# A change to a kernel

A Trainium2 kernel in Tile for eight cores. Each change is traced through the code before it is run; then its result is given, and at the end why.

## The inputs

From the reference program:

~~~python
kernel_name = 'mk_prb_d1_jaxref_r2_11a9bf'
_drawn_inputs = setup_float32
def setup_float32(seed: int=0):
    np.random.seed(seed)
    _w = jnp.asarray
    def _L0_attn_setup():
        import jax, jax.numpy as jnp
        import numpy as np
        B, S, E = (2, 1024, 512)
        H, W_SIZE = (16, 128)
        D = E // H
        key = jax.random.key(0)
        ks = jax.random.split(key, 7)
        std = 1.0 / np.sqrt(E)
        return {'x': jax.random.normal(ks[0], (B, S, E), dtype=jnp.float32), 'Wq': jax.random.normal(ks[1], (E, E), dtype=jnp.float32) * std, 'bq': jax.random.normal(ks[2], (E,), dtype=jnp.float32) * std, 'Wk': jax.random.normal(ks[3], (E, E), dtype=jnp.float32) * std, 'bk': jax.random.normal(ks[4], (E,), dtype=jnp.float32) * std, 'Wv': jax.random.normal(ks[5], (E, E), dtype=jnp.float32) * std, 'bv': jax.random.normal(ks[6], (E,), dtype=jnp.float32) * std}
    _L0_attn_in = _L0_attn_setup()
    def _L0_ffn_setup():
        import math
        import jax, jax.numpy as jnp
        import numpy as np
        CAPACITY_FACTOR = 1.25
        key = jax.random.key(0)
        ks = jax.random.split(key, 5)
        B, S, H, F, E = (4, 2048, 512, 512, 32)
        scale_in = 1.0 / math.sqrt(H)
        scale_mid = 1.0 / math.sqrt(F)
        return {'x': jax.random.normal(ks[0], (B, S, H), dtype=jnp.float32), 'w_router': jax.random.normal(ks[1], (H, E), dtype=jnp.float32) * scale_in, 'w_gate': jax.random.normal(ks[2], (E, H, F), dtype=jnp.float32) * scale_in, 'w_up': jax.random.normal(ks[3], (E, H, F), dtype=jnp.float32) * scale_in, 'w_down': jax.random.normal(ks[4], (E, F, H), dtype=jnp.float32) * scale_mid}
    _L0_ffn_in = _L0_ffn_setup()
    _d = {'L0_attn_x': _L0_attn_in['x'], 'L0_attn_Wq': _L0_attn_in['Wq'], 'L0_attn_bq': _L0_attn_in['bq'], 'L0_attn_Wk': _L0_attn_in['Wk'], 'L0_attn_bk': _L0_attn_in['bk'], 'L0_attn_Wv': _L0_attn_in['Wv'], 'L0_attn_bv': _L0_attn_in['bv'], 'L0_ffn_w_router': _L0_ffn_in['w_router'], 'L0_ffn_w_gate': _L0_ffn_in['w_gate'], 'L0_ffn_w_up': _L0_ffn_in['w_up'], 'L0_ffn_w_down': _L0_ffn_in['w_down']}
    _x0 = _d['L0_attn_x']
    _d['L0_attn_x'] = jax.random.normal(jax.random.fold_in(jax.random.key(0), 1), (8, 1024, 512), dtype=_x0.dtype)
    del _x0
    return _d
def setup_float32(seed=0):
    import zlib
    import numpy as np
    out = dict(_drawn_inputs(seed))
    spreads = {}
    factors = {'L0_attn_Wq': 2.833, 'L0_attn_bq': 8.0, 'L0_attn_bk': 8.0, 'L0_attn_bv': 8.0}
    for name, (base, spread) in spreads.items():
        noise = np.random.default_rng([zlib.crc32(name.encode()), seed]).standard_normal(out[name].shape)
        drawn = base * np.exp(spread * noise) if base else spread * noise
        out[name] = jnp.asarray(drawn.astype(out[name].dtype))
    for name, factor in factors.items():
        out[name] = (out[name] * factor).astype(out[name].dtype)
    return out
def setup_inputs():
    return {k: jnp.asarray(v).astype(jnp.bfloat16) for k, v in setup_float32(0).items()}
~~~

## The kernel

This version passes the check below.

~~~python
from contextlib import ExitStack
import concourse.bass as bass
import concourse.tile as tile
from concourse import mybir
from concourse.kernels.custom_comms.operand import get_peer_info
from concourse.libnrt import ArmIdentity
from concourse.masks import make_identity
BF = mybir.dt.bfloat16
F32 = mybir.dt.float32
I32 = mybir.dt.int32
U32 = mybir.dt.uint32
ALU = mybir.AluOpType
ACTF = mybir.ActivationFunctionType
AX = mybir.AxisListType
P = 128
NB = 8
E = 512
H = 16
D = 32
NE = 32
EL = 4
C = 320
CR = 321
G8 = [list(range(8))]
SCALE = float(D) ** -0.5
CORES = {}
for _k in range(128):
    _a = ArmIdentity(_k, n=128)
    CORES[_a.logical] = _a.pa
def input_shard_spec():
    shard = ("core_a", "core_b", "hbm")
    return {
        "L0_ffn_w_gate": (shard, None, None),
        "L0_ffn_w_up": (shard, None, None),
        "L0_ffn_w_down": (shard, None, None),
    }
def kernel(tc, ins, outs):
    nc = tc.nc
    x = ins["L0_attn_x"]
    out = outs[0]
    xflat = x[:, :, :].rearrange("b s e -> (b s) e")
    oflat = out[:, :, :].rearrange("b s e -> (b s) e")
    pid_sp = nc.sync.partition_id()
    pid_v = nc.vector.partition_id()
    ctx = ExitStack()
    with ctx:
        const = ctx.enter_context(tc.tile_pool(name="const", bufs=1))
        big = ctx.enter_context(tc.tile_pool(name="big", bufs=1))
        work = ctx.enter_context(tc.tile_pool(name="work", bufs=2))
        ppool = ctx.enter_context(tc.tile_pool(name="pp", bufs=4))
        spsum = ctx.enter_context(tc.tile_pool(name="sps", bufs=2, space=bass.MemoryType.PSUM))
        mpsum = ctx.enter_context(tc.tile_pool(name="mps", bufs=4, space=bass.MemoryType.PSUM))
        def mm_tile(shape, dt=F32):
            return mpsum.tile(shape, dt, name="mm", tag="mm")
        man = ctx.enter_context(tc.manual_schedule(engines={mybir.EngineType.PE, mybir.EngineType.Activation,
                                                            mybir.EngineType.DVE, mybir.EngineType.Pool}))
        wr = const.tile([P, 4, NE], BF, name="wr")
        nc.scalar.dma_start(out=wr[:], in_=ins["L0_ffn_w_router"][:, :].rearrange("(t p) e -> p t e", p=P))
        xs = big.tile([P, NB, E], BF, name="xs")
        for i in range(4):
            nc.sync.dma_start(
                out=xs[:, 2 * i:2 * i + 2, :],
                in_=x[bass.ds(pid_sp, 1), i * 256:(i + 1) * 256, :].rearrange("o (n p) e -> p (o n) e", p=P),
            )
        wall = ppool.tile([P, 3, 4, E], BF, name="wall", tag="pt")
        for m, n in enumerate(("Wq", "Wk", "Wv")):
            nc.sync.dma_start(out=wall[:, m], in_=ins["L0_attn_" + n][:, :].rearrange("(t p) k -> p t k", p=P))
        braw = const.tile([16, 3, D], BF, name="braw")
        for m, n in enumerate(("bq", "bk", "bv")):
            nc.sync.dma_start(out=braw[:, m, :], in_=ins["L0_attn_" + n][:].rearrange("(c d) -> c d", d=D))
        arena = big.tile([P, 34816], BF, name="arena")
        wexp = arena[:, 0:24576].rearrange("p (e m t f) -> p e m t f", e=EL, m=3, t=4)
        xg = arena[:, 24576:29696].rearrange("p (g f) -> p g f", g=10)
        xgT = arena[:, 29696:34816].rearrange("p (t s) -> p t s", t=4)
        recv = arena[:, 18432:34816].rearrange("p (b r f) -> p b r f", b=4, r=8)
        lo_ref = arena[:, 12288:16384].rearrange("p (l c) -> p l c", c=64)
        oh = arena[:, 16384:20480].rearrange("p (l c) -> p l c", c=64)
        hi_ref = arena[:, 20480:21760].rearrange("p (a b c) -> p a b c", b=5, c=64)
        c_ref = arena[:, 21760:23040].rearrange("p (g c) -> p g c", c=64)
        eqh = arena[:, 23040:24320].rearrange("p (g c) -> p g c", c=64)
        pl = arena[:, 29696:32256].rearrange("p (k g c) -> p k g c", k=2, c=64)
        def load_experts(which, behind):
            for el, k in which:
                n = ("w_gate", "w_up", "w_down")[k]
                d = nc.sync.dma_start(out=wexp[:, el, k], in_=ins["L0_ffn_" + n][el, :, :].rearrange("(t p) f -> p t f", p=P))
                if behind is None:
                    continue
                tc.add_manual_dep(d.ins, behind.ins.name, mybir.DependencyInfo(mybir.DependencyClass.Sync, mybir.DependencyReason.DATA),
                                  reason="leave the queues to more urgent transfers")
        load_experts([(0, 0), (0, 1)], None)
        ident = const.tile([P, P], BF, name="ident")
        make_identity(nc, ident[:])
        ones = const.tile([P, P], BF, name="ones")
        nc.vector.memset(ones[:], 1.0)
        warm = const.tile([P, 1], F32, name="warm")
        nc.vector.memset(warm[:], 0.0)
        nc.scalar.activation(out=warm[:], in_=warm[:], func=ACTF.Exp)
        desc32 = const.tile([P, NE], F32, name="desc32")
        nc.gpsimd.iota(desc32[:], pattern=[[-1, NE]], base=NE, channel_multiplier=0, allow_small_or_imprecise_dtypes=True)
        i8 = const.tile([P, 8], F32, name="i8")
        nc.gpsimd.iota(i8[:], pattern=[[1, 8]], base=0, channel_multiplier=0, allow_small_or_imprecise_dtypes=True)
        mhalf = const.tile([P, NB], F32, name="mhalf")
        nc.gpsimd.memset(mhalf[:], -0.5)
        tri = const.tile([P, P], BF, name="tri")
        nc.gpsimd.affine_select(out=tri[:], in_=ones[:], pattern=[[1, P]], compare_op=ALU.is_gt, fill=0.0,
                                base=0, channel_multiplier=-1)
        iotap = const.tile([P, 1], F32, name="iotap")
        nc.gpsimd.iota(iotap[:], pattern=[[0, 1]], base=0, channel_multiplier=1, allow_small_or_imprecise_dtypes=True)
        nc.gpsimd.iota(lo_ref, pattern=[[1, 64], [0, 64]], base=0, channel_multiplier=0, allow_small_or_imprecise_dtypes=True)
        descb = const.tile([P, NE], BF, name="descb")
        nc.vector.tensor_copy(descb[:], desc32[:])
        identf = const.tile([P, P], F32, name="identf")
        nc.vector.tensor_copy(identf[:], ident[:])
        myc = const.tile([P, EL], F32, name="myc")
        nc.vector.tensor_copy(myc[:], desc32[:, bass.ds(pid_v * EL, EL)])
        slot0 = const.tile([P, 1], F32, name="slot0")
        nc.vector.tensor_scalar(out=slot0[:], in0=myc[:, 0:1], scalar1=512.0, scalar2=None, op0=ALU.mult)
        before = const.tile([P, 8], F32, name="before")
        nc.vector.tensor_copy(before[:, 0:1], i8[:, bass.ds(pid_v, 1)])
        nc.vector.tensor_scalar(out=before[:], in0=i8[:], scalar1=before[:, 0:1], scalar2=None, op0=ALU.is_lt)
        for _ in range(7):
            idle = mm_tile([P, 4, P])
            nc.tensor.matmul(idle[:], lhsT=ones[:], rhs=ones[:].unsqueeze(1).to_broadcast([P, 4, P]), start=True, stop=True)
        csum = mm_tile([P, NE])
        for kt in range(4):
            nc.tensor.matmul(csum[:], lhsT=ones[:], rhs=wr[:, kt, :], start=(kt == 0), stop=(kt == 3))
        wc = const.tile([P, 4, NE], F32, name="wc")
        csb = const.tile([P, NE], F32, name="csb")
        nc.vector.tensor_scalar(out=csb[:], in0=csum[:], scalar1=-1.0 / E, scalar2=None, op0=ALU.mult)
        nc.vector.tensor_tensor(out=wc[:], in0=wr[:], in1=csb[:].unsqueeze(1).to_broadcast([P, 4, NE]), op=ALU.add)
        whi = const.tile([P, 4, NE], BF, name="whi")
        nc.vector.tensor_copy(whi[:], wc[:])
        wlo = const.tile([P, 4, NE], BF, name="wlo")
        nc.vector.tensor_tensor(out=wlo[:], in0=wc[:], in1=whi[:], op=ALU.subtract)
        xT = ppool.tile([P, 4, NB * P], BF, name="xT", tag="pt")
        logit = big.tile([P, NB, NE], F32, name="logit")
        mx = big.tile([P, NB], F32, name="mx")
        m2 = big.tile([P, NB], F32, name="m2")
        t0 = big.tile([P, NB, NE], BF, name="t0")
        oneh = big.tile([P, NB, NE], BF, name="oneh")
        xn = big.tile([P, NB, E], BF, name="xn", tag="xn")
        xnT = big.tile([P, 4, NB * P], BF, name="xnT")
        st = big.tile([P, NB, 6], F32, name="st")
        mv = big.tile([P, NB, 2], F32, name="mv")
        rs = big.tile([P, NB], F32, name="rs")
        def raw_transposes(blk):
            pt = mm_tile([P, 4, P], BF)
            for kt in range(4):
                nc.tensor.transpose(pt[:, kt, :], xs[:, blk, kt * P:(kt + 1) * P], ident[:])
            nc.scalar.copy(xT[:, :, blk * P:(blk + 1) * P], pt[:])
        lg = spsum.tile([P, NB, NE], F32, name="lg", tag="sp")
        def route(blk):
            for kt in range(4):
                for w in (whi, wlo):
                    nc.tensor.matmul(lg[:, blk, :], lhsT=xT[:, kt, blk * P:(blk + 1) * P], rhs=w[:, kt, :],
                                     start=(kt == 0 and w is whi), stop=(kt == 3 and w is wlo))
        def choose():
            nc.vector.tensor_reduce(out=mx[:], in_=lg[:], axis=AX.X, op=ALU.max)
            nc.vector.tensor_tensor(out=t0[:], in0=lg[:], in1=mx[:].unsqueeze(2).to_broadcast([P, NB, NE]), op=ALU.is_equal)
            nc.vector.tensor_tensor(out=t0[:], in0=t0[:], in1=descb[:].unsqueeze(1).to_broadcast([P, NB, NE]), op=ALU.mult)
            nc.vector.tensor_reduce(out=m2[:], in_=t0[:], axis=AX.X, op=ALU.max)
            nc.vector.tensor_tensor(out=oneh[:], in0=t0[:], in1=m2[:].unsqueeze(2).to_broadcast([P, NB, NE]), op=ALU.is_equal)
        def rstd(dst, var, n):
            nc.gpsimd.tensor_scalar(out=dst, in0=var, scalar1=1e-5, scalar2=None, op0=ALU.add)
            nc.gpsimd.tensor_tensor(out=dst, in0=dst, in1=mhalf[:, 0:n], op=ALU.pow)
        def normalise(b):
            nc.vector.tensor_scalar(out=xn[:, b, :], in0=xs[:, b, :], scalar1=mv[:, b, 0:1], scalar2=rs[:, b:b + 1],
                                    op0=ALU.subtract, op1=ALU.mult)
        def xn_transposes(b, eng):
            pt = mm_tile([P, 4, P], BF)
            for kt in range(4):
                nc.tensor.transpose(pt[:, kt, :], xn[:, b, kt * P:(kt + 1) * P], ident[:])
            eng(xnT[:, :, b * P:(b + 1) * P], pt[:])
        wT = ppool.tile([P, 3, 4, E], BF, name="wT", tag="pt")
        vT = ppool.tile([P, 4, NB * P], BF, name="vT", tag="pt")
        def w_transposes(m, kt, eng):
            pt = mm_tile([P, 4, P], BF)
            for et in range(4):
                nc.tensor.transpose(pt[:, et, :], wall[:, m, et, kt * P:(kt + 1) * P], ident[:])
            eng(wT[:, m, kt, :], pt[:].rearrange("p a b -> p (a b)"))
        act_copy, dve_copy = nc.scalar.copy, nc.vector.tensor_copy
        raw_transposes(0)
        raw_transposes(1)
        for i in range(1, 4):
            raw_transposes(2 * i)
            route(2 * i - 2)
            raw_transposes(2 * i + 1)
            route(2 * i - 1)
        route(6)
        route(7)
        for b in range(NB):
            nc.vector.bn_stats(st[:, b, :], xs[:, b, :])
            if b:
                nc.vector.bn_aggr(mv[:, b - 1, :], st[:, b - 1, :])
            if b == 4:
                rstd(rs[:, 0:4], mv[:, 0:4, 1], 4)
            if b == 6:
                rstd(rs[:, 4:6], mv[:, 4:6, 1], 2)
        nc.vector.bn_aggr(mv[:, 7, :], st[:, 7, :])
        rstd(rs[:, 6:8], mv[:, 6:8, 1], 2)
        nc.gpsimd.iota(hi_ref, pattern=[[8, 4], [1, 5], [0, 64]], base=0, channel_multiplier=0, allow_small_or_imprecise_dtypes=True)
        nc.gpsimd.iota(c_ref, pattern=[[0, 20], [1, 64]], base=0, channel_multiplier=0, allow_small_or_imprecise_dtypes=True)
        w_transposes(0, 0, act_copy)
        w_transposes(0, 1, act_copy)
        for b in range(8):
            normalise(b)
        for b in range(4):
            xn_transposes(b, act_copy)
        w_transposes(0, 2, dve_copy)
        w_transposes(0, 3, dve_copy)
        for b in range(4, 6):
            xn_transposes(b, act_copy)
        for b in range(6, 8):
            xn_transposes(b, dve_copy)
        bias16 = const.tile([P, 3, 16], F32, name="bias16")
        brep = const.tile([16, 3, 4, D], BF, name="brep")
        nc.gpsimd.tensor_copy(brep[:], braw[:].unsqueeze(2).to_broadcast([16, 3, 4, D]))
        bp = mm_tile([P, 3, 16], BF)
        for m in range(3):
            nc.tensor.transpose(bp[:, m, :], brep[:, m].rearrange("c j d -> c (j d)"), ident[0:16, 0:16])
        nc.scalar.copy(bias16[:], bp[:])
        nc.scalar.copy(logit[:], lg[:])
        comb = const.tile([104, 2, 10], F32, name="comb")
        nc.gpsimd.memset(comb[:], 0.0)
        for r0 in (0, 64):
            for k, w in ((0, 128.0), (20, 1.0)):
                nc.gpsimd.affine_select(out=comb[:], in_=comb[:], pattern=[[-1, 2], [-2, 10]], compare_op=ALU.not_equal, fill=w,
                                        base=-(r0 + k), channel_multiplier=1)
        qT = big.tile([P, 4, NB * P], BF, name="qT")
        kT = big.tile([P, 4, NB * P], BF, name="kT")
        xv = xnT[:].rearrange("p k (q j t) -> p k q j t", q=4, j=4)
        def project(m, dst, c0):
            dv = dst[:].rearrange("p q (t c) -> p c q t", c=16)
            pt = mm_tile([P, 2, 4, 64])
            for c2 in range(2):
                for kt in range(4):
                    for j in range(4):
                        nc.tensor.matmul(pt[32 * j:32 * j + 32, c2, :, :],
                                         lhsT=wT[:, m, kt, (c0 + c2) * D:(c0 + c2 + 1) * D],
                                         rhs=xv[:, kt, :, j, :], start=(kt == 0), stop=(kt == 3))
            for c2 in range(2):
                c = c0 + c2
                nc.scalar.activation(out=dv[:, c], in_=pt[:, c2], func=ACTF.Identity, bias=bias16[:, m, c:c + 1])
        units = [(0, qT, c0) for c0 in range(0, 16, 2)] + [(1, kT, c0) for c0 in range(0, 16, 2)] + [(2, vT, c0) for c0 in range(0, 16, 2)]
        def qk(n):
            for _ in range(n):
                if units:
                    project(*units.pop(0))
        choose()
        qk(1)
        w_transposes(1, 0, act_copy)
        w_transposes(1, 1, act_copy)
        ct = mm_tile([NB, P])
        nc.tensor.transpose(ct[:], m2[:], identf[:])
        cn = mm_tile([NB, NE])
        for b in range(NB):
            nc.tensor.matmul(cn[:], lhsT=ones[:, 0:NB], rhs=oneh[:, b, :], start=(b == 0), stop=(b == NB - 1))
        pay = big.tile([NB, P + NE], F32, name="pay")
        nc.vector.tensor_copy(pay[:, 0:P], ct[:])
        paid = nc.vector.tensor_copy(pay[:, P:P + NE], cn[:])
        rec = big.tile([NB, 8, P + NE], F32, name="rec")
        with tc.collective(replica_groups=G8, shared_outs=[rec[:]], sems=1, stream="r") as cc:
            (rs0,) = cc.sems
            cc.remote_dma_broadcast_einops(rec[:], pay[:], remote_sem=rs0, repeat="R p f -> S p R f")
            cc.wait_inc(rs0, 16, acquire=[rec[:]])
        load_experts([(0, 2), (1, 0), (1, 1), (1, 2)], paid)
        qk(1)
        w_transposes(1, 2, act_copy)
        w_transposes(1, 3, act_copy)
        qk(1)
        selcol = const.tile([P, NB, 40], BF, name="selcol")
        nc.gpsimd.memset(selcol[:], 0.0)
        for r0 in (0, 32):
            nc.gpsimd.affine_select(out=selcol[:], in_=selcol[:], pattern=[[1, NB], [-1, 40]], compare_op=ALU.not_equal, fill=1.0,
                                    base=r0, channel_multiplier=0)
        far8 = const.tile([40, 3, NB], F32, name="far8")
        far = const.tile([40, NB, P], BF, name="far")
        stk = const.tile([40, 2, 8 * (D + 1)], BF, name="stk")
        hi40 = const.tile([40, 2, 8 * (D + 1)], BF, name="hi40")
        v1 = big.tile([P, NB, H, D + 1], BF, name="v1")
        nc.gpsimd.memset(far8[:], 0.0)
        nc.gpsimd.memset(stk[:], 0.0)
        for r0 in (0, 32):
            nc.gpsimd.iota(far8[r0:r0 + 8, 0, :], pattern=[[1, NB]], base=0, channel_multiplier=-1, allow_small_or_imprecise_dtypes=True)
            fr = far8[r0:r0 + 8]
            nc.gpsimd.tensor_tensor(out=fr[:, 1], in0=fr[:, 0], in1=fr[:, 0], op=ALU.mult)
            nc.gpsimd.tensor_scalar(out=fr[:, 2], in0=fr[:, 1], scalar1=1.5, scalar2=None, op0=ALU.is_ge)
        nc.gpsimd.memset(v1[:, :, :, D:D + 1], 1.0)
        tks = big.tile([104, 64], F32, name="tks")
        nc.vector.memset(tks[:], 0.0)
        cps = mm_tile([P, 64])
        for c in range(8):
            nc.tensor.transpose(cps[:, c * 8:(c + 1) * 8], rec[:, c, 0:P], identf[0:NB, 0:NB])
        eqm = big.tile([P, 64, EL], BF, name="eqm")
        nc.vector.tensor_tensor(out=eqm[:], in0=cps[:].unsqueeze(2).to_broadcast([P, 64, EL]),
                                in1=myc[:].unsqueeze(1).to_broadcast([P, 64, EL]), op=ALU.is_equal)
        qk(1)
        tot = mm_tile([64, EL])
        for el in range(EL):
            nc.tensor.matmul(tot[:, el:el + 1], lhsT=eqm[:, :, el], rhs=ones[:, 0:1], start=True, stop=True)
        slb = big.tile([P, 64], F32, name="slb")
        nc.vector.tensor_scalar(out=slb[:], in0=cps[:], scalar1=-512.0, scalar2=slot0[:, 0:1], op0=ALU.mult, op1=ALU.add)
        totm = big.tile([64, 64, EL], BF, name="totm")
        nc.vector.tensor_tensor(out=totm[:], in0=tri[0:64, 0:64].unsqueeze(2).to_broadcast([64, 64, EL]),
                                in1=tot[:].unsqueeze(1).to_broadcast([64, 64, EL]), op=ALU.mult)
        qk(1)
        pos = mm_tile([P, 64, EL])
        nc.tensor.matmul(pos[:], lhsT=tri[:], rhs=eqm[:], start=True, stop=False)
        nc.tensor.matmul(pos[:], lhsT=ones[0:64, :], rhs=totm[:], start=False, stop=True)
        selp = big.tile([P, NB, NE], F32, name="selp")
        posm = selp[:].rearrange("p b (c e) -> p (b c) e", e=EL)
        nc.vector.scalar_tensor_tensor(out=posm, in0=pos[:], scalar=511.0, in1=eqm[:], op0=ALU.min, op1=ALU.mult)
        red = big.tile([P, 64], F32, name="red")
        nc.vector.tensor_reduce(out=red[:], in_=posm, axis=AX.X, op=ALU.add)
        sli = big.tile([P, 64], I32, name="sli")
        nc.vector.tensor_tensor(out=sli[:], in0=red[:], in1=slb[:], op=ALU.add)
        hii = big.tile([P, 64], I32, name="hii")
        nc.vector.tensor_scalar(out=hii[:], in0=sli[:], scalar1=6, scalar2=None, op0=ALU.logical_shift_right)
        hif = big.tile([P, 64], BF, name="hif")
        nc.vector.tensor_copy(hif[:], hii[:])
        nc.vector.tensor_tensor(out=eqh, in0=hif[:].unsqueeze(1).to_broadcast([P, 20, 64]),
                                in1=hi_ref.rearrange("p a b c -> p (a b) c"), op=ALU.is_equal)
        qk(1)
        nc.scalar.activation(out=pl[:, 1], in_=eqh, func=ACTF.Copy, scale=iotap[:, 0:1])
        loi = big.tile([P, 64], I32, name="loi")
        nc.vector.tensor_scalar(out=loi[:], in0=sli[:], scalar1=63, scalar2=None, op0=ALU.bitwise_and)
        lof = big.tile([P, 64], BF, name="lof")
        nc.vector.tensor_copy(lof[:], loi[:])
        nc.vector.tensor_tensor(out=pl[:, 0], in0=eqh, in1=c_ref, op=ALU.mult)
        for c0 in range(0, 64, 16):
            nc.vector.tensor_tensor(out=oh[:, :, c0:c0 + 16], in0=lof[:, c0:c0 + 16].unsqueeze(1).to_broadcast([P, 64, 16]),
                                    in1=lo_ref[:, :, c0:c0 + 16], op=ALU.is_equal)
        plv = pl.rearrange("p k g c -> p (k g) c")
        tk = mm_tile([104, 64])
        for k in range(0, 64, 2):
            if k % 32 == 0:
                qk(3 if k == 0 else 1)
            for o in range(2):
                nc.tensor.matmul(tk[64 * o:64 * o + 40], lhsT=plv[:, :, k + o], rhs=oh[:, :, k + o], start=(k == 0), stop=(k == 62))
        qk(1)
        nc.vector.tensor_copy(tks[0:40], tk[0:40])
        nc.vector.tensor_copy(tks[64:104], tk[64:104])
        ti = mm_tile([P, 10])
        for o in range(2):
            nc.tensor.matmul(ti[64 * o:64 * o + 64, :], lhsT=tks[:], rhs=comb[:, o, :], start=True, stop=True)
        idx = big.tile([P, 10], U32, name="idx")
        nc.vector.tensor_copy(idx[:], ti[:])
        onesf = const.tile([1, P], F32, name="onesf")
        nc.vector.memset(onesf[:], 1.0)
        cb = big.tile([1, 8, NE], F32, name="cb")
        cbs = big.tile([1, NE], F32, name="cbs")
        bmys = big.tile([P, 1, NE], F32, name="bmys")
        gpos = big.tile([P, NB], F32, name="gpos")
        yrow = big.tile([P, NB], U32, name="yrow")
        gs = big.tile([P, NB], F32, name="gs")
        gate = big.tile([P, NB], F32, name="gate")
        def result_rows():
            nc.vector.tensor_tensor(out=cb[:], in0=rec[0:1, :, P:P + NE], in1=before[0:1, :].unsqueeze(2).to_broadcast([1, 8, NE]), op=ALU.mult)
            nc.vector.tensor_reduce(out=cbs[:], in_=cb[:].rearrange("p c e -> p e c"), axis=AX.X, op=ALU.add)
            bmy = mm_tile([P, NE])
            nc.tensor.matmul(bmy[:], lhsT=onesf[:], rhs=cbs[:], start=True, stop=True)
            nc.vector.tensor_copy(bmys[:, 0], bmy[:])
            pc = mm_tile([P, NB, NE])
            for b in range(NB - 1):
                nc.tensor.matmul(pc[:, b + 1:NB, :], lhsT=ones[:],
                                 rhs=oneh[:, b:b + 1, :].to_broadcast([P, NB - 1 - b, NE]),
                                 start=(b == 0), stop=False, skip_group_check=True)
            nc.tensor.matmul(pc[:], lhsT=tri[:], rhs=oneh[:], start=False, stop=True, skip_group_check=True)
            nc.vector.tensor_tensor(out=selp[:], in0=pc[:], in1=bmys[:].to_broadcast([P, NB, NE]), op=ALU.add)
        def result_rows2():
            nc.vector.tensor_tensor(out=selp[:], in0=selp[:], in1=oneh[:], op=ALU.mult)
            nc.vector.tensor_reduce(out=gpos[:], in_=selp[:], axis=AX.X, op=ALU.add)
            nc.vector.tensor_scalar(out=gpos[:], in0=gpos[:], scalar1=float(C), scalar2=float(CR * NE), op0=ALU.min, op1=ALU.add)
            nc.vector.scalar_tensor_tensor(out=yrow[:], in0=m2[:], scalar=-float(CR), in1=gpos[:], op0=ALU.mult, op1=ALU.add)
            ex = selp
            nc.vector.tensor_tensor(out=ex[:], in0=logit[:], in1=mx[:].unsqueeze(2).to_broadcast([P, NB, NE]), op=ALU.subtract)
            nc.vector.tensor_tensor(out=ex[:], in0=ex[:], in1=rs[:].unsqueeze(2).to_broadcast([P, NB, NE]), op=ALU.mult)
            nc.scalar.activation(out=ex[:], in_=ex[:], func=ACTF.Exp)
            nc.vector.tensor_reduce(out=gs[:], in_=ex[:], axis=AX.X, op=ALU.add)
            nc.vector.reciprocal(gate[:], gs[:])
        stm = big.tile([P, 10, 6], F32, name="stm")
        mvm = big.tile([P, 10, 2], F32, name="mvm")
        rsm = big.tile([P, 10], F32, name="rsm")
        def gather(g0, g1):
            for g in range(g0, g1):
                last = nc.gpsimd.indirect_dma_start(out=xg[:, g, :], out_offset=None, in_=xflat,
                                                    in_offset=bass.IndirectOffsetOnAxis(ap=idx[:, g:g + 1], axis=0))
            return last
        def row_stats(g0, g1):
            for g in range(g0, g1):
                nc.vector.bn_stats(stm[:, g, :], xg[:, g, :])
                last = nc.vector.bn_aggr(mvm[:, g, :], stm[:, g, :])
            rstd(rsm[:, g0:g1], mvm[:, g0:g1, 1], g1 - g0)
            return last
        def row_norm(g0, g1):
            res = []
            for g in range(g0, g1):
                xq = work.tile([P, E], BF, name="xq", bufs=3)
                nc.vector.tensor_scalar(out=xq[:], in0=xg[:, g, :], scalar1=mvm[:, g, 0:1], scalar2=rsm[:, g:g + 1],
                                        op0=ALU.subtract, op1=ALU.mult)
                res.append((g, xq))
            return res
        def row_transposes(rows):
            for g, xq in rows:
                pt = mm_tile([P, 4, P], BF)
                for kt in range(4):
                    nc.tensor.transpose(pt[:, kt, :], xq[:, kt * P:(kt + 1) * P], ident[:])
                nc.vector.tensor_copy(xgT[:, :, g * P:(g + 1) * P], pt[:])
        gather(0, 6)
        qk(1)
        w_transposes(2, 0, act_copy)
        result_rows()
        qk(1)
        w_transposes(2, 1, act_copy)
        row_stats(0, 3)
        later = gather(6, 10)
        qk(1)
        w_transposes(2, 2, act_copy)
        qk(1)
        w_transposes(2, 3, act_copy)
        load_experts([(2, 0), (2, 1), (2, 2), (3, 0), (3, 1), (3, 2)], later)
        for b in range(NB):
            nc.gpsimd.tensor_tensor(out=xs[:, b, :], in0=xs[:, b, :], in1=xn[:, b, :], op=ALU.add)
        rsum = logit[:, 0:4, :].rearrange("p a (b c d e) -> p (a b) c d e", b=2, c=2, e=1)
        base = xs
        pts = {}
        def far_sums():
            for hh in range(2):
                vs = mm_tile([40, 8 * (D + 1)])
                for jb in range(NB):
                    nc.tensor.matmul(vs[:], lhsT=selcol[:, jb, :], rhs=v1[:, jb, hh * 8:(hh + 1) * 8, :],
                                     start=(jb == 0), stop=(jb == NB - 1))
                nc.vector.tensor_copy(hi40[:, hh, :], vs[:])
                nc.vector.tensor_copy(stk[0:8, hh, :], hi40[0:8, hh, :])
                nc.vector.tensor_tensor(out=stk[32:40, hh, :], in0=vs[32:40, :], in1=hi40[32:40, hh, :], op=ALU.subtract)
        def p_tile(jb):
            if 3 <= jb < 6:
                return arena[:, (jb - 3) * 6144:(jb - 2) * 6144].rearrange("p (h i) -> p h i", h=H)
            t = ppool.tile([P, H, 3 * P], BF, name="pt", tag="pt")
            return t[:]
        def s_pair(jb, q):
            i0 = max(jb - 1, 0)
            n = (min(jb + 2, NB) - i0) * P
            if q == 0:
                pts[jb] = p_tile(jb)
            pt = pts[jb]
            sps = [spsum.tile([P, 2, 512], F32, name="sp", tag="sp") for _ in range(2)]
            for r in range(4):
                nc.tensor.matmul(sps[r // 2][:, r % 2, 0:n], lhsT=kT[r * D:(r + 1) * D, q, jb * P:(jb + 1) * P],
                                 rhs=qT[r * D:(r + 1) * D, q, i0 * P:i0 * P + n], start=True, stop=True)
            c0 = (i0 - jb + 1) * P
            for u in range(2):
                h = 4 * q + 2 * u
                nc.scalar.activation(out=pt[:, h:h + 2, c0:c0 + n], in_=sps[u][:, :, 0:n], func=ACTF.Exp, scale=SCALE)
            if q % 2:
                hs = slice(4 * q - 4, 4 * q + 4)
                if jb > 0:
                    nc.gpsimd.affine_select(out=pt[:, hs, 0:P], in_=pt[:, hs, 0:P], pattern=[[0, 8], [1, P]],
                                            compare_op=ALU.is_gt, fill=1.0, base=0, channel_multiplier=-1)
                if jb < NB - 1:
                    nc.gpsimd.affine_select(out=pt[:, hs, 2 * P:3 * P], in_=pt[:, hs, 2 * P:3 * P], pattern=[[0, 8], [-1, P]],
                                            compare_op=ALU.is_ge, fill=1.0, base=0, channel_multiplier=1)
        def pv(ib):
            at = work.tile([P, 2, 8, D], BF, name="at")
            for hh in range(2):
                po = mm_tile([P, 8, D + 1])
                nc.tensor.matmul(po[:], lhsT=far[:, ib, :], rhs=stk[:, hh, :], start=True, stop=False, skip_group_check=True)
                for hl in range(8):
                    h = hh * 8 + hl
                    for kb in range(max(ib - 1, 0), min(ib + 2, NB)):
                        cc0 = (ib - kb + 1) * P
                        nc.tensor.matmul(po[:, hl, :], lhsT=pts[kb][:, h, cc0:cc0 + P], rhs=v1[:, kb, h, :],
                                         start=False, stop=(hl == 7 and kb == min(ib + 1, NB - 1)), skip_group_check=True)
                ri = rsum[:, ib, hh]
                nc.vector.reciprocal(ri, po[:, :, D:D + 1])
                nc.vector.tensor_tensor(out=at[:, hh], in0=po[:, :, 0:D], in1=ri.to_broadcast([P, 8, D]), op=ALU.mult)
                if hh:
                    nc.vector.tensor_tensor(out=base[:, ib, :], in0=at[:].rearrange("p a h d -> p (a h d)"), in1=base[:, ib, :], op=ALU.add)
                s_some()
        s_todo = [(jb, q) for jb in range(NB) for q in range(4)]
        def s_some(n=1):
            for _ in range(n):
                if s_todo:
                    s_pair(*s_todo.pop(0))
        ybuf = nc.dram_tensor("ybuf", [8, EL, CR, E], BF)
        rows = row_norm(0, 3)
        result_rows2()
        qk(4)
        row_transposes(rows)
        row_stats(3, 5)
        v1_todo = list(range(NB))
        def v1_some(n=1):
            for _ in range(n):
                if v1_todo and not units:
                    jb = v1_todo.pop(0)
                    pt = mm_tile([P, 4, P], BF)
                    for q in range(4):
                        nc.tensor.transpose(pt[:, q, :], vT[:, q, jb * P:(jb + 1) * P], ident[:])
                    nc.vector.tensor_copy(v1[:, jb, :, 0:D], pt[:].rearrange("p q (j d) -> p (q j) d", d=D))
        for el in range(EL):
            hT = work.tile([P, 4, CR], BF, name="hT")
            nc.vector.memset(hT[:, :, C:CR], 0.0)
            for ft in range(4):
                pg = mm_tile([P, C])
                for kt in range(4):
                    nc.tensor.matmul(pg[:], lhsT=wexp[:, el, 0, kt, ft * P:(ft + 1) * P], rhs=xgT[:, kt, el * C:(el + 1) * C],
                                     start=(kt == 0), stop=(kt == 3))
                pu = mm_tile([P, C])
                for kt in range(4):
                    nc.tensor.matmul(pu[:], lhsT=wexp[:, el, 1, kt, ft * P:(ft + 1) * P], rhs=xgT[:, kt, el * C:(el + 1) * C],
                                     start=(kt == 0), stop=(kt == 3))
                th = work.tile([P, C], BF, name="th")
                nc.scalar.activation(out=th[:], in_=pg[:], func=ACTF.Tanh, scale=0.5)
                sg = work.tile([P, C], BF, name="sg")
                nc.vector.scalar_tensor_tensor(out=sg[:], in0=th[:], scalar=1.0, in1=pg[:], op0=ALU.add, op1=ALU.mult)
                nc.vector.scalar_tensor_tensor(out=hT[:, ft, 0:C], in0=sg[:], scalar=0.5, in1=pu[:], op0=ALU.mult, op1=ALU.mult)
                s_some(2 if el and ft == 2 else 1)
                if el < 2:
                    qk(1)
                if ft == 3 and el == 1:
                    nc.gpsimd.tensor_copy(far[:], far8[:, 2, :].unsqueeze(2).to_broadcast([40, NB, P]))
                if ft == 0 and el < 2:
                    row_stats(*((5, 8), (8, 10))[el])
                if ft == 1 and el < EL - 1:
                    rows = row_norm(*((3, 5), (5, 8), (8, 10))[el])
            if el < EL - 1:
                row_transposes(rows)
            else:
                far_sums()
            if el > 0:
                v1_some(4)
            s_some()
            ys = work.tile([107, 3, E], BF, name="ys", bufs=1)
            hv = hT[:].rearrange("p t (m c) -> p t c m", c=3)
            for c in range(3):
                py = mm_tile([P, E])
                for ft in range(4):
                    nc.tensor.matmul(py[0:107, :], lhsT=hv[:, ft, c, :], rhs=wexp[:, el, 2, ft, :], start=(ft == 0), stop=(ft == 3))
                if c == 1 and el > 0:
                    s_some()
                if c == 1:
                    nc.scalar.copy(ys[:, c, :], py[0:107, :])
                else:
                    nc.vector.tensor_copy(ys[:, c, :], py[0:107, :])
            dst = ybuf[:, el, :, :].rearrange("r (m c) h -> r m (c h)", c=3)
            with tc.collective(replica_groups=G8, shared_outs=[dst], sems=1, stream="y") as cc:
                (s,) = cc.sems
                cc.remote_dma_broadcast_einops(dst, ys[:].rearrange("p c h -> p (c h)"), remote_sem=s,
                                               repeat="R p f -> S R p f")
                cc.wait_inc(s, 16, acquire=[dst])
        yga = big.tile([P, 4, E], BF, name="yga")
        ygb = big.tile([P, 4, E], BF, name="ygb", tag="xn")
        def gather_results(ib):
            nc.gpsimd.indirect_dma_start(out=(yga if ib < 4 else ygb)[:, ib % 4, :], out_offset=None, in_=ybuf[:, :, :, :].rearrange("r e s h -> (r e s) h"),
                                         in_offset=bass.IndirectOffsetOnAxis(ap=yrow[:, ib:ib + 1], axis=0))
        def finish_tile(cc, s, ib):
            bs = base[:, ib, :]
            nc.vector.scalar_tensor_tensor(out=bs, in0=(yga if ib < 4 else ygb)[:, ib % 4, :], scalar=gate[:, ib:ib + 1], in1=bs, op0=ALU.mult, op1=ALU.add)
            send_tile(cc, s, ib, bs)
        def send_tile(cc, s, ib, bs):
            for arm in tc.SwitchCoreId([mybir.EngineType.Pool], n=128):
                rank = arm.logical % 8
                root = arm.logical - rank
                to = get_peer_info(arm.pa, CORES[root])
                cc.remote_dma(recv[:, ib % 4, rank, :], bs, remote_sem=s, pid=to.peer_pid, routing_id=to.peer_routing_id,
                              dma_engine_mask=to.peer_dma_mask)
                if rank == 0:
                    n = sum(bin(get_peer_info(CORES[root + k], arm.pa).peer_dma_mask).count("1") for k in range(8))
                    cc.wait_inc(s, n, acquire=[recv[:, ib % 4]])
            (nc.sync if ib % 2 else nc.scalar).dma_start(out=out[:, ib * P:(ib + 1) * P, :].rearrange("b p e -> p b e"), in_=recv[:, ib % 4])
        for ib in range(NB):
            while s_todo and s_todo[0][0] <= ib + 1:
                s_some()
            pv(ib)
        gathered = 0
        for ib0, n in ((0, 4), (4, 2), (6, 2)):
            with tc.collective(replica_groups=G8, shared_outs=[recv[:, ib0 % 4:ib0 % 4 + n]], sems=n, stream="o",
                               alternate_barrier_sems=True) as cc:
                for ib in range(ib0, ib0 + n):
                    while gathered < min(2 * ib + 2, NB):
                        gather_results(gathered)
                        gathered += 1
                    finish_tile(cc, cc.sems[ib - ib0], ib)
        good = t0[:, 0:4, :].rearrange("p a b -> p (a b)")
        nc.vector.tensor_scalar(out=good, in0=logit[:, 0:4, :].rearrange("p a b -> p (a b)"), scalar1=1e-30, scalar2=None, op0=ALU.is_ge)
        gp = mm_tile([NB, NB * H])
        nc.tensor.matmul(gp[:], lhsT=ones[:, 0:NB], rhs=good, start=True, stop=True)
        gf = pay[:, 0:16]
        nc.vector.tensor_reduce(out=gf[:, 0:1], in_=gp[:], axis=AX.X, op=ALU.add)
        nc.vector.tensor_copy(gf[:, 1:16], gf[:, 0:1].to_broadcast([NB, 15]))
        gr = rec[:, :, 0:16]
        with tc.collective(replica_groups=G8, shared_outs=[gr], sems=1, stream="r") as cc:
            (sg0,) = cc.sems
            cc.remote_dma_broadcast_einops(gr, gf, remote_sem=sg0, repeat="R p f -> S p R f")
            cc.wait_inc(sg0, 16, acquire=[gr])
        gm = const.tile([NB, 1], F32, name="gm")
        nc.vector.tensor_reduce(out=gm[:], in_=gr[:, :, 0], axis=AX.X, op=ALU.min)
        unsafe = const.tile([NB, 1], I32, name="unsafe")
        nc.vector.tensor_scalar(out=unsafe[:], in0=gm[:], scalar1=float(P * NB * H), scalar2=None, op0=ALU.is_lt)
        fb = ppool.tile([P, 3072], F32, name="fb", tag="pt")
        fo = ppool.tile([P, NB, E], BF, name="fo", tag="pt")
        sv = fb[:, 0:384]
        fs = fb[:, 384:912].rearrange("p (h d) -> p h d", d=D + 1)
        acc = fb[:, 912:1424]
        ov = fb[:, 1424:1457]
        nm = fb[:, 1460:1461]
        e0 = fb[:, 1462:1463]
        fbb = fb[:, 1536:3072].bitcast(BF)
        pb = fbb[:, 0:384]
        pT = fbb[:, 384:768]
        xf = fbb[:, 768:1280]
        xnf = fbb[:, 1280:1792]
        def exact_tile(ib):
            nc.sync.dma_start(out=xf, in_=x[bass.ds(pid_sp, 1), ib * P:(ib + 1) * P, :].rearrange("o p e -> p (o e)"))
            for hh in range(2):
                fp = mm_tile([P, 8, D + 1])
                nc.tensor.matmul(fp[:], lhsT=far[:, ib, :], rhs=stk[:, hh, :], start=True, stop=True)
                nc.vector.tensor_copy(fs[:, hh * 8:hh * 8 + 8, :], fp[:])
            j0, j1 = max(ib - 1, 0), min(ib + 2, NB)
            n = (j1 - j0) * P
            for h in range(H):
                q, r = divmod(h, 4)
                sp = mm_tile([P, 384])
                nc.tensor.matmul(sp[:, 0:n], lhsT=qT[r * D:(r + 1) * D, q, ib * P:(ib + 1) * P],
                                 rhs=kT[r * D:(r + 1) * D, q, j0 * P:j1 * P], start=True, stop=True)
                nc.vector.tensor_scalar(out=sv[:, 0:n], in0=sp[:, 0:n], scalar1=SCALE, scalar2=None, op0=ALU.mult)
                if ib > 0:
                    nc.gpsimd.affine_select(out=sv[:, 0:P], in_=sv[:, 0:P], pattern=[[1, P]], compare_op=ALU.is_ge, fill=0.0,
                                            base=0, channel_multiplier=-1)
                if ib < NB - 1:
                    nc.gpsimd.affine_select(out=sv[:, n - P:n], in_=sv[:, n - P:n], pattern=[[-1, P]], compare_op=ALU.is_gt, fill=0.0,
                                            base=0, channel_multiplier=1)
                nc.vector.tensor_reduce(out=nm, in_=sv[:, 0:n], axis=AX.X, op=ALU.max)
                nc.vector.tensor_scalar(out=nm, in0=nm, scalar1=0.0, scalar2=-1.0, op0=ALU.max, op1=ALU.mult)
                nc.scalar.activation(out=pb[:, 0:n], in_=sv[:, 0:n], func=ACTF.Exp, bias=nm)
                nc.scalar.activation(out=e0, in_=nm, func=ACTF.Exp)
                tp = mm_tile([P, 384], BF)
                for k in range(j1 - j0):
                    nc.tensor.transpose(tp[:, k * P:(k + 1) * P], pb[:, k * P:(k + 1) * P], ident[:])
                nc.vector.tensor_copy(pT[:, 0:n], tp[:, 0:n])
                po = mm_tile([P, D + 1])
                for k in range(j1 - j0):
                    nc.tensor.matmul(po[:], lhsT=pT[:, k * P:(k + 1) * P], rhs=v1[:, j0 + k, h, :], start=(k == 0), stop=(k == j1 - j0 - 1))
                nc.vector.scalar_tensor_tensor(out=ov, in0=fs[:, h, :], scalar=e0, in1=po[:], op0=ALU.mult, op1=ALU.add)
                nc.vector.reciprocal(ov[:, D:D + 1], ov[:, D:D + 1])
                nc.vector.tensor_scalar(out=acc[:, h * D:(h + 1) * D], in0=ov[:, 0:D], scalar1=ov[:, D:D + 1], scalar2=None, op0=ALU.mult)
            nc.vector.tensor_scalar(out=xnf, in0=xf, scalar1=mv[:, ib, 0:1], scalar2=rs[:, ib:ib + 1], op0=ALU.subtract, op1=ALU.mult)
            nc.vector.tensor_tensor(out=acc, in0=acc, in1=xf, op=ALU.add)
            nc.vector.tensor_tensor(out=acc, in0=acc, in1=xnf, op=ALU.add)
            nc.vector.scalar_tensor_tensor(out=fo[:, ib, :], in0=(yga if ib < 4 else ygb)[:, ib % 4, :], scalar=gate[:, ib:ib + 1], in1=acc,
                                           op0=ALU.mult, op1=ALU.add)
        flag = nc.values_load(unsafe[0:1, 0:1], min_val=0, max_val=1)
        with tc.If(flag > 0):
            for ib0 in (0, 4):
                with tc.collective(replica_groups=G8, shared_outs=[recv[:]], sems=4, stream="o", alternate_barrier_sems=True) as cc:
                    for ib in range(ib0, ib0 + 4):
                        exact_tile(ib)
                        send_tile(cc, cc.sems[ib - ib0], ib, fo[:, ib, :])
~~~

## The check

Each version is built for the chip and then run in the instruction-level simulator with its race detector on. The run must end, and the outputs must be finite and agree with the reference within bounds. A version can fail by a data race, a semaphore race, a deadlock, NaN or inf, wrong values, a read of memory that it has not written, or a refusal by the build. The simulator fills memory that was never written with NaN and refuses most reads of bytes that still belong to an earlier tile. Tile gives a tile its slot at its first write; tiles of one tag take their slots in the order in which the code first writes them, while other ready work may be reordered; a deadlock over slots is found when the kernel is built.

## Change 1, to the kernel above

~~~diff
--- before.py
+++ after.py
@@ -240,7 +240,10 @@
                                          rhs=xv[:, kt, :, j, :], start=(kt == 0), stop=(kt == 3))
             for c2 in range(2):
                 c = c0 + c2
-                nc.scalar.activation(out=dv[:, c], in_=pt[:, c2], func=ACTF.Identity, bias=bias16[:, m, c:c + 1])
+                if m == 2 and c2:
+                    nc.vector.tensor_scalar(out=dv[:, c], in0=pt[:, c2], scalar1=bias16[:, m, c:c + 1], scalar2=None, op0=ALU.add)
+                else:
+                    nc.scalar.activation(out=dv[:, c], in_=pt[:, c2], func=ACTF.Identity, bias=bias16[:, m, c:c + 1])
         units = [(0, qT, c0) for c0 in range(0, 16, 2)] + [(1, kT, c0) for c0 in range(0, 16, 2)] + [(2, vT, c0) for c0 in range(0, 16, 2)]
         def qk(n):
             for _ in range(n):
@@ -406,21 +409,6 @@
                 for kt in range(4):
                     nc.tensor.transpose(pt[:, kt, :], xq[:, kt * P:(kt + 1) * P], ident[:])
                 nc.vector.tensor_copy(xgT[:, :, g * P:(g + 1) * P], pt[:])
-        gather(0, 6)
-        qk(1)
-        w_transposes(2, 0, act_copy)
-        result_rows()
-        qk(1)
-        w_transposes(2, 1, act_copy)
-        row_stats(0, 3)
-        later = gather(6, 10)
-        qk(1)
-        w_transposes(2, 2, act_copy)
-        qk(1)
-        w_transposes(2, 3, act_copy)
-        load_experts([(2, 0), (2, 1), (2, 2), (3, 0), (3, 1), (3, 2)], later)
-        for b in range(NB):
-            nc.gpsimd.tensor_tensor(out=xs[:, b, :], in0=xs[:, b, :], in1=xn[:, b, :], op=ALU.add)
         rsum = logit[:, 0:4, :].rearrange("p a (b c d e) -> p (a b) c d e", b=2, c=2, e=1)
         base = xs
         pts = {}
@@ -434,8 +422,9 @@
                 nc.vector.tensor_copy(stk[0:8, hh, :], hi40[0:8, hh, :])
                 nc.vector.tensor_tensor(out=stk[32:40, hh, :], in0=vs[32:40, :], in1=hi40[32:40, hh, :], op=ALU.subtract)
         def p_tile(jb):
-            if 3 <= jb < 6:
-                return arena[:, (jb - 3) * 6144:(jb - 2) * 6144].rearrange("p (h i) -> p h i", h=H)
+            if jb in (3, 4, 6):
+                k = (3, 4, 6).index(jb)
+                return arena[:, k * 6144:(k + 1) * 6144].rearrange("p (h i) -> p h i", h=H)
             t = ppool.tile([P, H, 3 * P], BF, name="pt", tag="pt")
             return t[:]
         def s_pair(jb, q):
@@ -476,17 +465,38 @@
                 nc.vector.tensor_tensor(out=at[:, hh], in0=po[:, :, 0:D], in1=ri.to_broadcast([P, 8, D]), op=ALU.mult)
                 if hh:
                     nc.vector.tensor_tensor(out=base[:, ib, :], in0=at[:].rearrange("p a h d -> p (a h d)"), in1=base[:, ib, :], op=ALU.add)
-                s_some()
+                if s_todo and (s_todo[0][0] < 7 or ib > 1):
+                    s_some()
         s_todo = [(jb, q) for jb in range(NB) for q in range(4)]
         def s_some(n=1):
             for _ in range(n):
                 if s_todo:
                     s_pair(*s_todo.pop(0))
+        gather(0, 6)
+        qk(1)
+        w_transposes(2, 0, act_copy)
+        result_rows()
+        qk(1)
+        w_transposes(2, 1, act_copy)
+        row_stats(0, 3)
+        later = gather(6, 10)
+        qk(1)
+        w_transposes(2, 2, act_copy)
+        qk(1)
+        w_transposes(2, 3, act_copy)
+        qk(1)
+        s_some()
+        load_experts([(2, 0), (2, 1), (2, 2), (3, 0), (3, 1), (3, 2)], later)
         ybuf = nc.dram_tensor("ybuf", [8, EL, CR, E], BF)
         rows = row_norm(0, 3)
         result_rows2()
-        qk(4)
+        qk(1)
+        s_some()
+        qk(1)
+        s_some()
+        qk(1)
         row_transposes(rows)
+        s_some()
         row_stats(3, 5)
         v1_todo = list(range(NB))
         def v1_some(n=1):
@@ -514,9 +524,12 @@
                 sg = work.tile([P, C], BF, name="sg")
                 nc.vector.scalar_tensor_tensor(out=sg[:], in0=th[:], scalar=1.0, in1=pg[:], op0=ALU.add, op1=ALU.mult)
                 nc.vector.scalar_tensor_tensor(out=hT[:, ft, 0:C], in0=sg[:], scalar=0.5, in1=pu[:], op0=ALU.mult, op1=ALU.mult)
-                s_some(2 if el and ft == 2 else 1)
-                if el < 2:
-                    qk(1)
+                if ft != 2 or el:
+                    s_some()
+                qk(1)
+                if el in (1, 2):
+                    b = (el - 1) * 4 + ft
+                    nc.gpsimd.tensor_tensor(out=xs[:, b, :], in0=xs[:, b, :], in1=xn[:, b, :], op=ALU.add)
                 if ft == 3 and el == 1:
                     nc.gpsimd.tensor_copy(far[:], far8[:, 2, :].unsqueeze(2).to_broadcast([40, NB, P]))
                 if ft == 0 and el < 2:
@@ -536,8 +549,9 @@
                 py = mm_tile([P, E])
                 for ft in range(4):
                     nc.tensor.matmul(py[0:107, :], lhsT=hv[:, ft, c, :], rhs=wexp[:, el, 2, ft, :], start=(ft == 0), stop=(ft == 3))
-                if c == 1 and el > 0:
+                if c == 0:
                     s_some()
+                    qk(1)
                 if c == 1:
                     nc.scalar.copy(ys[:, c, :], py[0:107, :])
                 else:
@@ -562,25 +576,32 @@
                 rank = arm.logical % 8
                 root = arm.logical - rank
                 to = get_peer_info(arm.pa, CORES[root])
-                cc.remote_dma(recv[:, ib % 4, rank, :], bs, remote_sem=s, pid=to.peer_pid, routing_id=to.peer_routing_id,
+                cc.remote_dma(slots[ib % 6][:, rank, :], bs, remote_sem=s, pid=to.peer_pid, routing_id=to.peer_routing_id,
                               dma_engine_mask=to.peer_dma_mask)
                 if rank == 0:
                     n = sum(bin(get_peer_info(CORES[root + k], arm.pa).peer_dma_mask).count("1") for k in range(8))
-                    cc.wait_inc(s, n, acquire=[recv[:, ib % 4]])
-            (nc.sync if ib % 2 else nc.scalar).dma_start(out=out[:, ib * P:(ib + 1) * P, :].rearrange("b p e -> p b e"), in_=recv[:, ib % 4])
-        for ib in range(NB):
+                    cc.wait_inc(s, n, acquire=[slots[ib % 6]])
+            (nc.sync if ib % 2 else nc.scalar).dma_start(out=out[:, ib * P:(ib + 1) * P, :].rearrange("b p e -> p b e"), in_=slots[ib % 6])
+        def pv_next(ib):
             while s_todo and s_todo[0][0] <= ib + 1:
                 s_some()
             pv(ib)
+        for ib in range(5):
+            pv_next(ib)
+        s_some(9)
+        recvx = pts[1].rearrange("p h i -> p (h i)")[:, 0:8 * E].rearrange("p (r f) -> p r f", f=E)
+        slots = [recv[:, 0], recv[:, 1], recv[:, 2], recv[:, 3], xnT[:].rearrange("p k (r f) -> p (k r) f", f=E), recvx]
         gathered = 0
-        for ib0, n in ((0, 4), (4, 2), (6, 2)):
-            with tc.collective(replica_groups=G8, shared_outs=[recv[:, ib0 % 4:ib0 % 4 + n]], sems=n, stream="o",
+        for ib0, n in ((0, 6), (6, 2)):
+            with tc.collective(replica_groups=G8, shared_outs=[slots[ib % 6] for ib in range(ib0, ib0 + n)], sems=n, stream="o",
                                alternate_barrier_sems=True) as cc:
                 for ib in range(ib0, ib0 + n):
                     while gathered < min(2 * ib + 2, NB):
                         gather_results(gathered)
                         gathered += 1
                     finish_tile(cc, cc.sems[ib - ib0], ib)
+                    if ib < 3:
+                        pv_next(5 + ib)
         good = t0[:, 0:4, :].rearrange("p a b -> p (a b)")
         nc.vector.tensor_scalar(out=good, in0=logit[:, 0:4, :].rearrange("p a b -> p (a b)"), scalar1=1e-30, scalar2=None, op0=ALU.is_ge)
         gp = mm_tile([NB, NB * H])
@@ -651,8 +672,9 @@
                                            op0=ALU.mult, op1=ALU.add)
         flag = nc.values_load(unsafe[0:1, 0:1], min_val=0, max_val=1)
         with tc.If(flag > 0):
-            for ib0 in (0, 4):
-                with tc.collective(replica_groups=G8, shared_outs=[recv[:]], sems=4, stream="o", alternate_barrier_sems=True) as cc:
-                    for ib in range(ib0, ib0 + 4):
+            for ib0, n in ((0, 6), (6, 2)):
+                with tc.collective(replica_groups=G8, shared_outs=[slots[ib % 6] for ib in range(ib0, ib0 + n)], sems=n, stream="o",
+                                   alternate_barrier_sems=True) as cc:
+                    for ib in range(ib0, ib0 + n):
                         exact_tile(ib)
                         send_tile(cc, cc.sems[ib - ib0], ib, fo[:, ib, :])
~~~

### Trace

1. The diff, hunk by hunk.
 - `project`: for `m == 2`, odd `c2` leaves PSUM through DVE rather than ACT (one `mm` bank, `vT`).
 - The gather, `w_transposes(2, *)` and expert-load block moves below `s_some`. It gains a `qk(1)` and score units, and its Pool residual adds leave.
 - `p_tile`: `jb` 3, 4, 6 live in `arena`; 5 moves to tag `pt`.
 - `pv`: its trailing `s_some()` gains a condition.
 - Expert loop: new `s_some`/`qk` counts, and the Pool adds on `xs`.
 - Output: six slots (four `recv`, `xnT`, `pts[1]`), collectives of 6 and 2, and `pv(5..7)` inside the first. The fallback does the same.

2. DVE drain. `pt` is [128, 2, 4, 64] fp32, 2 KiB, one bank. ACT reads `pt[:, 0]` and DVE reads `pt[:, 1]`, both from that bank. Could they collide? The Trainium skill's PSUM page says two engines reading one bank and quadrant collide. Tile's bank tracker orders any same-bank pair of two engines within a tensor, so a wait stands between them. The operands are legal: one PSUM input, a [P, 1] fp32 SBUF scalar, bf16 SBUF output. The arithmetic is the same x + bias.

3. Are `qT` and `kT` complete at the first `s_pair`? Each unit writes a strided pair of `c`, so all 16 q and k units are needed. Count of `qk`:
 - After `choose` 1, after the expert load 2, after `w_transposes(1, 3)` 3, after `eqm` 4, after `totm` 5, after `eqh` 6.
 - In the token loop 3 then 1, giving 10; after it 11.
 - In the moved block 12, 13, 14, 15, and the added one 16.

 Then comes `s_some()`. Exactly 16, so the score inputs exist. V units start after `w_transposes(2, 3)`.

4. Score schedule.
 - Before the expert loop, four calls: (0,0) to (0,3). `qk` reaches 19.
 - `el=0`: ft 0, 1, 3 give (1,0), (1,1), (1,2); then (1,3); at `c == 0`, (2,0). `qk` reaches 23 after ft 3, and 24 right after (2,0).
 - `el=1`, six calls: (2,1), (2,2), (2,3), (3,0), (3,1), (3,2).
 - `el=2`: (3,3), (4,0), (4,1), (4,2), (4,3), (5,0).
 - `el=3`: (5,1), (5,2), (5,3), (6,0), (6,1), (6,2).

5. Tag `pt`, four slots. First writes: `wall`, `xT`, `wT`, `pts[0]`, `vT`, then `pts` 1, 2, 5, 7, `fb`, `fo`. `pts[0]` is the fourth, and `vT` and `pts[1]` can take the slots of `xT` and `wall`, whose last reads precede them. `pts[2]` needs `wT`, yet (2,0) is written before unit 24, which still reads `wT`. Is this a cycle?
 - The ACT exp of (2,0) waits for PE's unit 24.
 - PE reaches unit 24 after the (2,0) matmuls, which need only `sps` slots freed by earlier exps.
 - Unit 24 needs an `mm` slot. Before it come unit 23, two row-transpose tiles and `py0`. Unit 23 drains on ACT ahead of the blocked exp and on DVE earlier; the row-transpose copies are earlier on DVE too.
 - `py0`'s copy follows unit 24's DVE drain, and that drain waits only on PE and on the ordered read of the same bank by ACT. That ACT read follows the exp, which PE releases.

 PE waits on nothing behind the exp, so no cycle forms.

6. `pts[5]` needs `vT`. `v1_some(4)` runs at `el=1` and `el=2`, with `units` empty, so all eight blocks are read before (5,0) at the `c == 0` of `el=2`. `far_sums` at `el=3` finds `v1` complete.

7. Arena tiles. `pts[3]` covers 0:6144, expert 0, written first in `el=1`; `pts[4]` covers expert 1, first in `el=2`; `pts[6]` covers 12288:18432, expert 2, first in `el=3`. Each expert's down matmuls come earlier in the code, and the WAR is tracked. `recv` begins at 18432, so it is disjoint from `pts[6]`, which `pv(5..7)` reads while `recv` fills.

8. `pv`. `pv(0)` hh 0 emits (6,3); hh 1 and `pv(1)` emit none, by `ib > 1`. `pv(2)` emits (7,0), (7,1); `pv(3)` the last two. `pts[7]` can take `pts[0]`'s slot, last read in `pv(1)`. `s_some(9)` finds an empty list. `pv(5)` reads `pts[6]` and `pv(6)` reads `pts[7]`, both complete.

9. `recvx` is `pts[1]`, last read by `pv(2)`. Its later uses, the fallback included, keep that tile live. Do `fb` and `fo` still find space? The slots are `pts[7]` or its successor, `pts[1]`, `pts[2]`, `pts[5]`. `pts[2]` ends at `pv(3)` and `pts[5]` at `pv(6)`, so two slots free. Tile allocates from a free pool at first write, so nothing forces `fb` onto `pts[1]`.

10. Cores other than rank 0 also run the output DMA from their own slots. Was every byte written? `xnT` holds all eight blocks. For `jb=1`, `i0=0`, `n=384`, `c0=0`: all columns of all 16 heads are written, so the 4096 elements of `recvx` are initialised. `xnT` as (k r) of 512 gives eight contiguous pieces. Its last readers are the `project` matmuls, long done; the fallback does not read it.

11. Collective order. The first takes tiles 0 to 5, one sem and one slot each; tiles 6 and 7 reuse slots 0 and 1 in a second collective whose `shared_outs` names them, so entry waits for their output DMAs. `pv(5)`, `pv(6)`, `pv(7)` come after `finish_tile` 0, 1, 2, before tiles 5, 6, 7 are finished. They use PE and DVE only. The fallback's collectives follow the `stream="r"` exchange among all cores.

12. Residual adds. `b = (el - 1) * 4 + ft` covers 0..7 once, before any `pv` writes `base`. `ygb` reuses tag `xn` after these reads.

13. Forecast: no fault was found. The riskiest new access is the exp of (2,0) into `wT`'s slot ahead of the last V unit; PE's independent path to unit 24 closes it. The remaining doubt is how the builder treats six scattered `shared_outs` and the long life of `pts[1]`.

Verdict before the run: it passes the check (chance of passing: 77 in 100).

### Result

The version passed the check.

## Why change 1 passed

A near version deadlocked:

~~~text
concourse.bass_interp.DeadlockException: Deadlock detected!
Tile pt_1696 (needed by I-1703, InstActivation from kernel.py::443) is waiting for a slot of tag 'pt' (without tag= or offset=, a tile's tag is its name) of pool 'pp' (bufs=4); all of that tag's slots are held by pt_1292, pt_1506, vT_208, wT_207.
Tile sp_1740 (needed by I-1742, InstMatmult from kernel.py::438) is waiting for a slot of tag 'sp' (without tag= or offset=, a tile's tag is its name) of pool 'sps' (bufs=2); all of that tag's slots are held by sp_1697, sp_1698.
If the tiles on a line above must be live at the same time, raise bufs= for their tag or give some of them another tag.
[cut]
~~~

From that version to this one (the hunks that bear on the fault; 3 others are left out):

~~~diff
--- before.py
+++ after.py
@@ -526,8 +525,10 @@
                 nc.vector.scalar_tensor_tensor(out=sg[:], in0=th[:], scalar=1.0, in1=pg[:], op0=ALU.add, op1=ALU.mult)
                 nc.vector.scalar_tensor_tensor(out=hT[:, ft, 0:C], in0=sg[:], scalar=0.5, in1=pu[:], op0=ALU.mult, op1=ALU.mult)
-                if ft != 2:
+                if ft != 2 or el:
                     s_some()
-                elif el < 3:
-                    qk(2)
+                qk(1)
+                if el in (1, 2):
+                    b = (el - 1) * 4 + ft
+                    nc.gpsimd.tensor_tensor(out=xs[:, b, :], in0=xs[:, b, :], in1=xn[:, b, :], op=ALU.add)
                 if ft == 3 and el == 1:
                     nc.gpsimd.tensor_copy(far[:], far8[:, 2, :].unsqueeze(2).to_broadcast([40, NB, P]))
@@ -551,4 +552,5 @@
                 if c == 0:
                     s_some()
+                    qk(1)
                 if c == 1:
                     nc.scalar.copy(ys[:, c, :], py[0:107, :])
~~~

The tight point is `pts[2]`, the third `pts` tile of tag `pt`. Its first write is the exp of (2,0), at `c == 0` of `el=0`. `pts[0]`, `pts[1]`, `wT` and `vT` then hold all four slots, so the exp needs `wT`'s, which is freed only after the last V unit, the 24th call of `project`.

In this version `qk(1)` on every `ft` brings the count from 19 to 23, and `qk(1)` straight after the `s_some()` at `c == 0` issues unit 24. On PE only (2,0)'s score matmuls come between `py0`'s matmuls and unit 24, and they need nothing from the blocked exp. Its `mm` slot comes from unit 23, whose drains are issued ahead of the blocked exp. PE reaches unit 24, `wT` is released, and the exp proceeds.

The near version had `elif el < 3:` with `qk(2)` once in each of the first three experts. Counting 19 units before the expert loop, as in this version, 21 were issued by (2,0) and the rest came later. The message names the loop: `pt_1696` waits while `pt_1292`, `pt_1506`, `vT_208` and `wT_207` hold the tag. The next score matmul waits for an `sp` slot held by `sp_1697` and `sp_1698`. These are (2,0)'s: `s_pair` creates its two `sp` tiles straight after the `pt` tile, and their numbers follow `pt_1696`. PE stops there, before the units that would free `wT`. The rule is from the code and message: on a queue that `manual_schedule` keeps in the written order, as PE's here, a slot's last reader must not sit behind work that waits for that slot, directly or through another tile.

The trace in hindsight. The forecast was right. Step 5 decided it, using the counts of steps 3 and 4: it found that `pts[2]` needs `wT`, that (2,0) is written before unit 24, and that PE still gets there. The near version's message shows that this was a real danger.

The entry wait in step 11 and the handling of six `shared_outs` in step 13 rested on collective behaviour that is not printed. The pass settles the doubts about `shared_outs` and the long life of `pts[1]` for the build and simulator. It settles nothing about the chip.

To carry over. When score units are moved ahead of the projections that still read a tile of the same tag, count which unit last reads the held slot and check that its engine reaches it before needing anything the blocked write must free.
